# A change to a kernel

A Trainium2 kernel in raw Bass. Each change is traced through the code before it is run; then its result is given, and at the end why.

## The inputs

The reference program's inputs, by name, type and shape:

~~~text
L0_attn_x: float32 [4, 2048, 512]
L0_attn_ln_g: float32 [512]
L0_attn_ln_b: float32 [512]
L0_attn_W_qkv: float32 [512, 1536]
L0_attn_b_qkv: float32 [1536]
L0_attn_W_gate: float32 [512, 512]
L0_attn_b_gate: float32 [512]
L0_attn_W_proj: float32 [512, 512]
L0_attn_b_proj: float32 [512]
L0_ffn_U1: float32 [512, 128]
L0_ffn_V1: float32 [128, 2048]
L0_ffn_b1: float32 [2048]
L0_ffn_U2: float32 [2048, 128]
L0_ffn_V2: float32 [128, 512]
L0_ffn_b2: float32 [512]
~~~

## The kernel

This version passes the check below. Parts that the changes do not touch are left out, as marked.

~~~python
import concourse.bass as bass
from concourse import mybir
from contextlib import ExitStack
F32 = mybir.dt.float32
F32R = mybir.dt.float32r
ALU = mybir.AluOpType
ACT = mybir.ActivationFunctionType
AX = mybir.AxisListType
P = 128
BATCHES = 4
SEQ = 2048
DM = 512
HEAD = 32
DFF = 2048
RANK = 128
KT = DM // P
HPG = P // HEAD
FT = DFF // P
PAIRS = FT // 2
CHUNKS = BATCHES * SEQ // P
POSITIONS = SEQ // P
GROUP = 2 * P
GROUPS = CHUNKS // 2
EPS = 1e-5
NH = DM // HEAD
class Chunk:
    def __init__(self, p, off):
        self.p, self.off = p, off
        self.slot = off % 4
        self.half = off % 2
        m = 4 * p + off if isinstance(p, int) else None
        self.exists = m is None or 0 <= m < CHUNKS
        self.first = m is not None and m < BATCHES
        self.row = (p + off // 4) * P
    def done(self, per=1, i=1):
        return self.p * (4 * per) + (per * self.off + i)
    def dmas(self):
        return self.p * 16 + 16 * (self.off // 4 + 1)
    def turned(self):
        return self.dmas() - (16 if self.slot == 0 else 0)
class Group:
    def __init__(self, p, off):
        self.p, self.off = p, off
        g = 2 * p + off if isinstance(p, int) else None
        self.exists = g is None or 0 <= g < GROUPS
    def done(self, per=1, i=1):
        return self.p * (2 * per) + (per * self.off + i)
    def chunk(self, a):
        return Chunk(self.p, 2 * self.off + a)
def wait(eng, sem, value):
    if isinstance(value, int) and value <= 0:
        return
    eng.wait_ge(sem, value)
def is_last(p):
    return isinstance(p, int) and p == POSITIONS
def steps(step):
    for p in range(POSITIONS + 1):
        for b in range(BATCHES):
            step(p, b)
def block_kernel(nc, x, ln_g, ln_b, w_qkv, b_qkv, w_gate, b_gate, w_proj, b_proj,
                 u1, v1, b1, u2, v2, b2, x_turned, out, carry_dram, rows_dram):
    ctx = ExitStack()
    with ctx:
        def sb(name, shape, dt=F32):
            return ctx.enter_context(nc.sbuf_tensor(name, shape, dt))
        def sb_over(name, over, shape, dt):
            with nc.sbuf_tensor(name, shape, F32) as first:
                pass
            return first, sb(over, shape, dt)
        def sem(name):
            return ctx.enter_context(nc.semaphore(name))
        wx_hi, wx_lo = sb("wx_hi", [P, KT, 4, DM], F32R), sb("wx_lo", [P, KT, 4, DM], F32R)
        wp_hi, wp_lo = sb("wp_hi", [P, KT, DM], F32R), sb("wp_lo", [P, KT, DM], F32R)
        u1_hi, u1_lo = sb("u1_hi", [P, KT, RANK], F32R), sb("u1_lo", [P, KT, RANK], F32R)
        v1_hi, v1_lo = sb("v1_hi", [P, FT, P], F32R), sb("v1_lo", [P, FT, P], F32R)
        u2_hi, u2_lo = sb("u2_hi", [P, FT, RANK], F32R), sb("u2_lo", [P, FT, RANK], F32R)
        v2_hi, v2_lo = sb("v2_hi", [P, DM], F32R), sb("v2_lo", [P, DM], F32R)
        GATE, KEY, QUERY, VALUE = range(4)
        bias = sb("bias", [P, 4, DM])
# ... lines 80 to 90 left out
        x1s = sb("x1s", [P, 4, DM])
        zs = sb("zs", [P, DM])
        gate = sb("gate", [P, DM])
        keys = sb("keys", [P, 2, DM])
# ... lines 95 to 104 left out
        zt_hi, zt_lo = sb("zt_hi", [P, KT, P], F32R), sb("zt_lo", [P, KT, P], F32R)
        query_t, key_t = sb("query_t", [P, KT, P]), sb("key_t", [P, KT, P])
        ot_hi, ot_lo = sb("ot_hi", [P, KT, P], F32R), sb("ot_lo", [P, KT, P], F32R)
        state = sb("state", [P, BATCHES + 1, KT, HEAD])
        probs = sb("probs", [P, HPG, KT * P])
        x1t_hi, x1t_lo = sb("x1t_hi", [P, KT, GROUP], F32R), sb("x1t_lo", [P, KT, GROUP], F32R)
        pt_hi, pt_lo = sb("pt_hi", [P, GROUP], F32R), sb("pt_lo", [P, GROUP], F32R)
        qt_hi, qt_lo = pt_hi, pt_lo
        SLOTS = 4
# ... lines 114 to 116 left out
        def bank(name):
            return ctx.enter_context(nc.psum_tensor(name, [P, DM], F32))
        scores = ctx.enter_context(nc.psum_tensor("scores", [P, HPG * DM], F32))
        ps_t, ps_c, ps_d, ps_b = (scores[:, j * DM:(j + 1) * DM] for j in range(HPG))
        ps_scores = [ps_t, ps_c, ps_d, ps_b]
        out_cols = scores[:, :].rearrange("p (j n) -> p j n", j=HPG)[:, :, 0:P]
        ps_a = bank("ps_a")
        ps_h = [bank("ps_h0"), bank("ps_h1")]
        ps_q = bank("ps_q")
        def state_of(c, turn=0):
            return state[:, (4 * c.p + c.off + BATCHES * (turn - 1)) % (BATCHES + 1), :, :]
        def state_cols(c):
            return ps_q[:, GROUP + c.half * KT * HEAD:GROUP + (c.half + 1) * KT * HEAD]
        names = """gate_bias vectors_turned cols_ready stage_hi stage_lo stage_bias consts_pool state_zero
            biases late_biases vectors wide bias_ready
            x_stats x_small z_ready xb_ready tz_done zt_hi_ready zt_ready
            gate_done gate_evac gate_sig gate_scale_ready
            key_done key_steps key_ready key_hi_ready key_lo_ready
            query_done query_steps value_done value_ready
            sums_done den_steps tk_done key_t_ready tq_done query_t_ready
            scores_done probs_ready state_done state_ready ot_done ot_hi_ready ot_ready
            y_done x1_steps x1_small z1_ready x1b_ready tx_done x1t_hi_ready x1t_ready
            p_done pt_hi_ready pt_ready h_done h_full_ready h_hi_ready h_lo_ready
            qacc_done qt_hi_ready qt_ready result_done result_ready carry_in""".split()
        s = {n: sem(n) for n in names}
        x_in = [sem(f"x_in{i}") for i in range(4)]
        xt_in = [sem(f"xt_in{i}") for i in range(4)]
        rows_out = [sem(f"rows_out{i}") for i in range(4)]
        rows_in = [sem(f"rows_in{i}") for i in range(4)]
        stored = [sem(f"stored{i}") for i in range(4)]
        carry_out = [sem(f"carry_out{i}") for i in range(4)]
        stage_in = [sem(f"stage_in{i}") for i in range(4 * KT)]
        wq_v = w_qkv.rearrange("(k p) n -> k p n", p=P)
        wg_v = w_gate.rearrange("(k p) n -> k p n", p=P)
        tiles = [(wg_v[k, :, :], wx_hi[:, k, GATE, :], wx_lo[:, k, GATE, :], None, None) for k in range(KT)]
        for group, third in ((KEY, 1), (QUERY, 0), (VALUE, 2)):
            tiles += [(wq_v[k, :, third * DM:(third + 1) * DM], wx_hi[:, k, group, :],
                       wx_lo[:, k, group, :], k, group) for k in range(KT)]
        wp_v = w_proj.rearrange("(f j v) n -> j f v n", f=KT, j=HPG)
        tiles += [(wp_v[k, :, :, :], wp_hi[:, k, :], wp_lo[:, k, :], None, None) for k in range(KT)]
        flat = "p k n -> p (k n)"
        tiles.append((u1.rearrange("(k p) n -> p k n", p=P), u1_hi[:, :, :].rearrange(flat),
                      u1_lo[:, :, :].rearrange(flat), None, None))
        for i in range(FT // 4):
            four = slice(4 * i, 4 * i + 4)
            tiles.append((v1[:, i * DM:(i + 1) * DM], v1_hi[:, four, :].rearrange(flat),
                          v1_lo[:, four, :].rearrange(flat), None, None))
        for i in range(FT // 4):
            four = slice(4 * i, 4 * i + 4)
            tiles.append((u2[i * DM:(i + 1) * DM, :].rearrange("(k p) n -> p k n", p=P),
                          u2_hi[:, four, :].rearrange(flat), u2_lo[:, four, :].rearrange(flat), None, None))
        tiles.append((v2, v2_hi[:, :], v2_lo[:, :], None, None))
        FIRST = 4 * KT
        early_tiles = range(FIRST, FIRST + 3)
        late_tiles = [range(FIRST + 3, FIRST + 9), range(FIRST + 9, FIRST + 12), range(FIRST + 12, len(tiles))]
        RING = 6
        stages = [x1s[:, i, :] for i in range(4)] + [h_full[:, i, :] for i in range(2)]
        stages += [keys[:, i, :] for i in range(2)] + [queries[:, :]]
        stages += [probs[:, i, :] for i in range(1, HPG)] + [values[:, i, :] for i in range(2)]
        stages += [t_[:, :, :].rearrange(flat) for t_ in (query_t, key_t)]
        def stage_of(t):
            return t if t < FIRST else t % RING
        def stage(t):
            return stages[stage_of(t)]
        turned_tiles = range(FIRST, FIRST + KT)
        def tile_landed(eng, t):
            here = [u for u in range(t + 1) if stage_of(u) == stage_of(t)]
            eng.wait_ge(stage_in[stage_of(t)], sum(16 * KT if u in turned_tiles else 16 for u in here))
        with_bias = [t for t, tile in enumerate(tiles) if tile[4] is not None]
        bias_order = [KEY, QUERY, VALUE]
# ... lines 187 to 189 left out
        def _(sp):
            def load_x(c):
                if not c.exists:
                    return
                wait(sp, s["x1_steps"], Chunk(c.p, c.off - 4).done(3, 1))
                sp.dma_start(xs[:, c.slot, :], x[c.slot, bass.ds(c.row, P), :]).then_inc(x_in[c.slot], 16)
                if c.p or c.off:
                    wait(sp, s["zt_ready"], Chunk(c.p, c.off - 2).done())
                    sp.dma_start(xt[:, c.half, :, :].rearrange(flat), x_turned[c.slot, c.row // P, :, :])\
                        .then_inc(xt_in[c.slot], 16)
            def means_out(c):
                if c.exists:
                    sp.wait_ge(s["x_stats"], c.done(2, 2))
                    sp.dma_start(rows_dram[c.slot, :].rearrange("(t a) -> t a", a=1), small[:, c.slot, 2:3])\
                        .then_inc(rows_out[c.slot], 16)
            def means_in(c):
                if c.exists:
                    sp.wait_ge(rows_out[c.slot], c.turned())
                    wait(sp, s["z_ready"], Chunk(c.p, c.off - 2).done())
                    sp.dma_start(rows[:, c.half, :],
                                 rows_dram[c.slot, :].rearrange("(a t) -> a t", a=1).broadcast_to([P, P]))\
                        .then_inc(rows_in[c.slot], 16)
            def store(c):
                sp.wait_ge(s["result_ready"], c.done())
                sp.dma_start(out[c.slot, bass.ds(c.row, P), :], x1s[:, c.slot, :]).then_inc(stored[c.slot], 16)
            at = 0
            for v, k in ((b1, FT), (ln_g, KT), (ln_b, KT)):
# ... lines 217 to 219 left out
            def load_tiles(ts):
                for t in ts:
                    src, slot = tiles[t][0], stage(t)
                    if t >= FIRST:
                        before = t % RING if t < FIRST + RING else t - RING
                        sp.wait_ge(s["stage_lo"], before + 1)
                        used = sum(w <= before for w in with_bias)
                        if used:
                            sp.wait_ge(s["stage_bias"], used)
                    if t in turned_tiles:
                        for f in range(KT):
                            sp.dma_start(slot[f * HEAD:(f + 1) * HEAD, :], src[f, :, :])\
                                .then_inc(stage_in[stage_of(t)], 16)
                        continue
                    dst = slot if len(src.shape) == 2 else slot.rearrange("p (k n) -> p k n", k=src.shape[1])
                    sp.dma_start(dst, src).then_inc(stage_in[stage_of(t)], 16)
            load_x(Chunk(0, 0))
            load_tiles(range(2 * KT))
            load_x(Chunk(0, 1))
            load_tiles(range(2 * KT, FIRST))
            load_x(Chunk(0, 2))
            means_out(Chunk(0, 1))
            load_tiles(range(FIRST, FIRST + 6))
            means_in(Chunk(0, 1))
            def step(p, b):
                if isinstance(p, int) and 4 * p + b < 2:
                    load_tiles((range(FIRST + 6, FIRST + 9), range(FIRST + 9, len(tiles)))[b])
                if b % 2:
                    g = Group(p, (b - 5) // 2)
                    for a in range(2):
                        if g.exists:
                            store(g.chunk(a))
                means_out(Chunk(p, b + 2))
                means_in(Chunk(p, b + 2))
                c = Chunk(p, b)
                if c.exists:
                    sp.wait_ge(s["den_steps"], c.done(6, 2))
                    sp.dma_start(carry_dram[c.slot:c.slot + 1, :], key_sums[P - 1:P, :])\
                        .then_inc(carry_out[c.slot], 16)
                after = Chunk(p, b + 1)
                if after.exists and not after.first:
                    sp.wait_ge(carry_out[c.slot], c.dmas())
                    sp.dma_start(key_sums[:, :], carry_dram[after.slot:after.slot + 1, :].broadcast_to([P, DM]))\
                        .then_inc(s["carry_in"], 16)
                load_x(Chunk(p, b + 3))
            steps(step)
            for i in range(4):
                sp.wait_ge(stored[i], 16 * POSITIONS)
                sp.wait_ge(carry_out[i], 16 * POSITIONS)
        @block.gpsimd
        def _(pool):
            E = nc.gpsimd
            E.memset(causal, 1.0).then_inc(s["consts_pool"], 1)
# ... lines 273 to 285 left out
            def tiny(out_, a, b, op, sem_):
                E.tensor_tensor(out_, a, b, op).then_inc(sem_, 1)
            def small_stats(c):
# ... lines 289 to 291 left out
                pool.wait_ge(s["x_stats"], c.done(2, 2))
                wait(pool, s["value_ready"], Chunk(c.p, c.off - 4).done())
                tiny(r[:, 0:1], var, eps_col[:, :], ALU.add, done)
                pool.wait_ge(done, c.done(5, 1))
# ... lines 296 to 301 left out
            def center(c):
                if not c.exists:
                    return
                mine = xt[:, c.half, :, :]
                pool.wait_ge(xt_in[c.slot], c.turned())
                pool.wait_ge(rows_in[c.slot], c.turned())
                E.tensor_tensor(mine, mine, rows[:, c.half, :].unsqueeze(1).broadcast_to([P, KT, P]),
                                ALU.subtract).then_inc(s["z_ready"], 1)
            def add_bias(c):
                if c.exists:
                    pool.wait_ge(s["x_stats"], c.done(2, 1))
                    if not (c.p or c.off):
                        pool.wait_ge(s["z_ready"], c.done())
                    E.tensor_tensor(xs[:, c.slot, :], xs[:, c.slot, :], bias_proj[:, :], ALU.add)\
                        .then_inc(s["xb_ready"], 1)
# ... lines 317 to 320 left out
            def h_tail(g, i):
                pool.wait_ge(s["h_hi_ready"], g.done(PAIRS, i + 1))
                E.tensor_tensor(h_lo[:, i % SLOTS, :], h_full[:, i % SLOTS, :], h_hi[:, i % SLOTS, :].bitcast(F32),
                                ALU.subtract).then_inc(s["h_lo_ready"], 1)
            def step(p, b):
                n, c, d = Chunk(p, b), Chunk(p, b - 1), Chunk(p, b - 2)
                ffn = Group(p, (b - 3) // 2) if b % 2 else Group(p, (b - 4) // 2)
                pairs = range(4) if b % 2 else range(4, 8)
                if d.exists:
                    pool.wait_ge(s["z1_ready"], d.done())
                    E.tensor_tensor(x1s[:, d.slot, :], x1s[:, d.slot, :], bias_out[:, :], ALU.add)\
                        .then_inc(s["x1b_ready"], 1)
                add_bias(n)
                if n.exists:
                    eps_wide = eps_col[:, :].broadcast_to([P, DM])
                    pool.wait_ge(s["key_steps"], n.done(3, 3))
                    E.tensor_tensor(keys[:, n.half, :], keys[:, n.half, :], eps_wide, ALU.add)\
                        .then_inc(s["key_ready"], 1)
                if n.exists:
                    pool.wait_ge(s["key_hi_ready"], n.done())
                    E.tensor_tensor(key_lo[:, :], keys[:, n.half, :], key_hi[:, :].bitcast(F32),
                                    ALU.subtract).then_inc(s["key_lo_ready"], 1)
                center(Chunk(p, b + 1))
                if ffn.exists and not is_last(p):
                    h_tail(ffn, pairs[0])
                    h_tail(ffn, pairs[1])
                    h_tail(ffn, pairs[2])
                    h_tail(ffn, pairs[3])
                if c.exists:
                    pool.wait_ge(s["x1_steps"], c.done(3, 3))
                    wait(pool, s["z1_ready"], d.done())
                    tiny(small1[:, 0:1], moments1[:, 1:2], eps_col[:, :], ALU.add, s["x1_small"])
                    pool.wait_ge(s["x1_small"], c.done(2, 1))
                    tiny(small1[:, 1:2], small1[:, 0:1], minus_half[:, :], ALU.pow, s["x1_small"])
                small_stats(Chunk(p, b + 2))
            steps(step)
        @block.scalar
        def _(act):
            E = nc.scalar
            act.dma_start(bias[:, GATE, :], b_gate.rearrange("(a n) -> a n", a=1).broadcast_to([P, DM]))\
                .then_inc(s["gate_bias"], 16)
            act.wait_ge(s["vectors_turned"], 1)
            E.activation(cols[:, :], ps_q[:, 0:FT + 2 * KT], ACT.Copy).then_inc(s["cols_ready"], 1)
            act.wait_ge(s["cols_ready"], 1)
            def z_head(c):
                if c.exists:
                    if c.p or c.off:
                        act.wait_ge(s["z_ready"], c.done())
                        act.wait_ge(s["value_done"], Chunk(c.p, c.off - 1).done())
                        turned = xt[:, c.half, :, :].rearrange(flat)
                    else:
                        act.wait_ge(s["tz_done"], c.done())
                        turned = ps_t[:, :]
                    E.activation(zt_hi[:, :, :].rearrange(flat), turned, ACT.Copy).then_inc(s["zt_hi_ready"], 1)
            def tile_heads(ts):
                for t in ts:
                    _, hi, _, k, _ = tiles[t]
                    tile_landed(act, t)
                    scale = 1.0 if k is None else g_cols[:, k:k + 1]
                    E.activation(hi, stage(t), ACT.Copy, scale=scale).then_inc(s["stage_hi"], 1)
            tile_heads(range(KT))
            z_head(Chunk(0, 0))
# ... lines 383 to 387 left out
            tile_heads(range(2 * KT, FIRST))
            act.dma_start(bias_proj[:, :], b_proj.rearrange("(a n) -> a n", a=1).broadcast_to([P, DM]))\
                .then_inc(s["late_biases"], 16)
            act.dma_start(bias_out[:, :], b2.rearrange("(a n) -> a n", a=1).broadcast_to([P, DM]))\
                .then_inc(s["late_biases"], 16)
            def gelu(g, i):
                act.wait_ge(s["h_done"], g.done(PAIRS, i + 1))
                for a in range(2):
                    last = E.activation(h_full[:, i % SLOTS, a * GROUP:(a + 1) * GROUP],
                                        ps_h[i % 2][:, a * GROUP:(a + 1) * GROUP], ACT.Gelu_apprx_tanh,
                                        bias=b1_cols[:, 2 * i + a:2 * i + a + 1])
                last.then_inc(s["h_full_ready"], 1)
            def step(p, b):
                n, c, d = Chunk(p, b), Chunk(p, b - 1), Chunk(p, b - 2)
                ffn = Group(p, (b - 3) // 2) if b % 2 else Group(p, (b - 4) // 2)
                pairs = range(4) if b % 2 else range(4, 8)
                if c.exists:
                    act.wait_ge(s["tq_done"], c.done())
                    E.activation(query_t[:, :, :].rearrange(flat), ps_t[:, :], ACT.Copy)\
                        .then_inc(s["query_t_ready"], 1)
                if n.exists:
                    act.wait_ge(s["gate_evac"], n.done())
                    E.activation(gate[:, :], gate[:, :], ACT.Sigmoid, accum_out=gate_sum[:, :])\
                        .then_inc(s["gate_sig"], 1)
                if isinstance(p, int) and 4 * p + b == 0:
                    tile_heads(early_tiles)
                if d.exists:
                    act.wait_ge(s["tx_done"], d.done())
                    E.activation(x1t_hi[:, :, d.half * P:(d.half + 1) * P],
                                 ps_t[:, :].rearrange("p (k n) -> p k n", k=KT), ACT.Copy)\
                        .then_inc(s["x1t_hi_ready"], 1)
                if c.exists:
                    act.wait_ge(s["tk_done"], c.done())
                    E.activation(key_t[:, :, :].rearrange(flat), ps_t[:, :], ACT.Copy)\
                        .then_inc(s["key_t_ready"], 1)
                if b % 2 and ffn.exists:
                    act.wait_ge(s["p_done"], ffn.done())
                    E.activation(pt_hi[:, :], ps_h[1][:, 0:GROUP], ACT.Copy).then_inc(s["pt_hi_ready"], 1)
                if ffn.exists and b % 2 == 0:
                    gelu(ffn, pairs[0])
                if n.exists:
                    act.wait_ge(s["key_ready"], n.done())
                    E.activation(key_hi[:, :], keys[:, n.half, :], ACT.Copy).then_inc(s["key_hi_ready"], 1)
                if ffn.exists:
                    if b % 2:
                        gelu(ffn, pairs[0])
                    gelu(ffn, pairs[1])
                if c.exists:
                    act.wait_ge(s["ot_done"], c.done())
                    E.activation(ot_hi[:, :, :], out_cols, ACT.Copy)\
                        .then_inc(s["ot_hi_ready"], 1)
                z_head(Chunk(p, b + 1))
                if ffn.exists:
                    gelu(ffn, pairs[2])
                    gelu(ffn, pairs[3])
                    if b % 2 == 0:
                        act.wait_ge(s["qacc_done"], ffn.done())
                        E.activation(qt_hi[:, :], ps_q[:, 0:GROUP], ACT.Copy).then_inc(s["qt_hi_ready"], 1)
                if isinstance(p, int) and 4 * p + b < 3:
                    tile_heads(late_tiles[b])
            steps(step)
        @block.vector
        def _(dve):
            E = nc.vector
            def x_stats_wait(c):
                if c.exists:
                    dve.wait_ge(x_in[c.slot], c.dmas())
                    before = Chunk(c.p, c.off - 4)
                    wait(dve, s["x_small"], before.done(5, 5))
                    if before.exists:
                        wait(dve, rows_out[c.slot], before.turned())
            def x_stats(c):
                if c.exists:
                    E.bn_stats(stats[:, c.slot, :], xs[:, c.slot, :]).then_inc(s["x_stats"], 1)
            def x_moments(c):
                if c.exists:
                    E.bn_aggr(small[:, c.slot, 2:4], stats[:, c.slot, :]).then_inc(s["x_stats"], 1)
            E.memset(state[:, :, :, :].rearrange("p b k n -> p (b k n)"), 0.0).then_inc(s["state_zero"], 1)
            def first_stats(m):
                x_stats_wait(Chunk(0, m))
                x_stats(Chunk(0, m))
                dve.wait_ge(s["x_stats"], 2 * m + 1)
                x_moments(Chunk(0, m))
            first_stats(0)
            dve.wait_ge(s["x_stats"], 2)
            E.tensor_scalar(zs[:, :], xs[:, 0, :], small[:, 0, 2:3], None, ALU.subtract).then_inc(s["z_ready"], 1)
            dve.wait_ge(s["cols_ready"], 1)
            def z_tail(c):
                if c.exists:
                    dve.wait_ge(s["zt_hi_ready"], c.done())
                    turned = xt[:, c.half, :, :].rearrange(flat) if c.p or c.off else ps_t[:, :]
                    E.tensor_tensor(zt_lo[:, :, :].rearrange(flat), turned,
                                    zt_hi[:, :, :].rearrange(flat).bitcast(F32), ALU.subtract)\
                        .then_inc(s["zt_ready"], 1)
            def tile_tails(ts):
                for t in ts:
                    _, hi, lo, k, _ = tiles[t]
                    dve.wait_ge(s["stage_hi"], t + 1)
                    if k is None:
                        E.tensor_tensor(lo, stage(t), hi.bitcast(F32), ALU.subtract)\
                            .then_inc(s["stage_lo"], 1)
                    else:
                        E.scalar_tensor_tensor(out=lo, in0=stage(t), scalar=g_cols[:, k:k + 1],
                                               in1=hi.bitcast(F32), op0=ALU.mult, op1=ALU.subtract)\
                            .then_inc(s["stage_lo"], 1)
# ... lines 493 to 497 left out
            def add_rows(i):
                dve.wait_ge(s["biases"], 16 * 3)
                dve.wait_ge(s["stage_bias"], KT * (i + 1))
                mine = bias[:, bias_order[i], :]
                E.tensor_tensor(mine, bias_banks[i][:, :], mine, ALU.add).then_inc(s["bias_ready"], 1)
                dve.wait_ge(s["bias_ready"], i + 1)
            def squared_relu(n, done, chain, ps, group, dst, between=lambda: None):
                dve.wait_ge(done, n.done())
                E.scalar_tensor_tensor(out=dst, in0=ps[:, :], scalar=small[:, n.slot, 4:5],
                                       in1=bias[:, group, :], op0=ALU.mult, op1=ALU.add).then_inc(chain, 1)
                dve.wait_ge(chain, n.done(3, 1))
                E.scalar_tensor_tensor(out=dst, in0=dst, scalar=gate_scale[:, 1:2], in1=gate[:, :],
                                       op0=ALU.mult, op1=ALU.mult).then_inc(chain, 1)
                between()
                dve.wait_ge(chain, n.done(3, 2))
                E.scalar_tensor_tensor(out=dst, in0=dst, scalar=0.0, in1=dst, op0=ALU.max, op1=ALU.mult)\
                    .then_inc(chain, 1)
            def h_head(g, i, tail=False):
                dve.wait_ge(s["h_full_ready"], g.done(PAIRS, i + 1))
                E.tensor_copy(h_hi[:, i % SLOTS, :], h_full[:, i % SLOTS, :]).then_inc(s["h_hi_ready"], 1)
                if tail:
                    dve.wait_ge(s["h_hi_ready"], g.done(PAIRS, i + 1))
                    dve.wait_ge(s["h_lo_ready"], g.done(PAIRS, i))
                    E.tensor_tensor(h_lo[:, i % SLOTS, :], h_full[:, i % SLOTS, :], h_hi[:, i % SLOTS, :].bitcast(F32),
                                    ALU.subtract).then_inc(s["h_lo_ready"], 1)
            def step(p, b):
# ... lines 524 to 527 left out
                def x1t_tail():
                    if d.exists:
                        dve.wait_ge(s["x1t_hi_ready"], d.done())
                        part = slice(d.half * P, (d.half + 1) * P)
                        E.tensor_tensor(x1t_lo[:, :, part], ps_t[:, :].rearrange("p (k n) -> p k n", k=KT),
                                        x1t_hi[:, :, part].bitcast(F32), ALU.subtract).then_inc(s["x1t_ready"], 1)
                if n.exists:
                    dve.wait_ge(s["gate_done"], n.done())
# ... lines 536 to 547 left out
                    dve.wait_ge(s["x_small"], n.done(5, 5))
                    if not c.exists:
                        add_rows(0)
                    squared_relu(n, s["key_done"], s["key_steps"], ps_b, KEY, keys[:, n.half, :],
                                 x1t_tail)
                else:
                    x1t_tail()
                if b % 2:
                    g = Group(p, (b - 5) // 2)
                    for a in range(2):
                        if g.exists:
                            r = g.chunk(a)
                            ps = (ps_c, ps_d)[a]
                            dve.wait_ge(s["result_done"], g.done(2, a + 1))
                            dve.wait_ge(s["x1b_ready"], r.done())
                            E.tensor_tensor(x1s[:, r.slot, :], ps[:, :], x1s[:, r.slot, :], ALU.add)\
                                .then_inc(s["result_ready"], 1)
                if n.exists:
                    if c.exists:
                        dve.wait_ge(s["tq_done"], c.done())
                    else:
                        add_rows(1)
                    squared_relu(n, s["query_done"], s["query_steps"], ps_a, QUERY, queries[:, :])
                if b % 2 and ffn.exists:
                    dve.wait_ge(s["pt_hi_ready"], ffn.done())
                    E.tensor_tensor(pt_lo[:, :], ps_h[1][:, 0:GROUP], pt_hi[:, :].bitcast(F32), ALU.subtract)\
                        .then_inc(s["pt_ready"], 1)
                if c.exists:
                    dve.wait_ge(s["scores_done"], c.done())
                    blocks = HPG * KT
                    E.tensor_tensor(probs[:, :, :].rearrange("p j (k t) -> p (j k) t", k=KT),
                                    scores[:, :].rearrange("p (g t) -> p g t", g=blocks),
                                    causal.unsqueeze(1).broadcast_to([P, blocks, P]), ALU.mult)\
                        .then_inc(s["probs_ready"], 1)
                if ffn.exists and b % 2 == 0:
                    h_head(ffn, pairs[0], finishing)
                    h_head(ffn, pairs[1], finishing)
                if n.exists:
                    if not c.exists:
                        add_rows(2)
                    dve.wait_ge(s["value_done"], n.done())
                    E.scalar_tensor_tensor(out=values[:, n.half, :], in0=ps_a[:, :],
                                           scalar=small[:, n.slot, 4:5], in1=bias[:, VALUE, :],
                                           op0=ALU.mult, op1=ALU.add).then_inc(s["value_ready"], 1)
                if isinstance(p, int) and 4 * p + b == 0:
                    tile_tails(early_tiles)
# ... lines 594 to 601 left out
                if c.exists:
                    dve.wait_ge(s["state_done"], c.done())
                    E.tensor_tensor(state_of(c, 1).rearrange(flat), state_cols(c), state_of(c).rearrange(flat),
                                    ALU.add).then_inc(s["state_ready"], 1)
                if ffn.exists and b % 2:
# ... lines 607 to 615 left out
                if n.exists:
                    den_steps = s["den_steps"]
                    dve.wait_ge(s["sums_done"], n.done())
                    if c.exists:
                        dve.wait_ge(carry_out[c.slot], c.dmas())
                    if n.first:
                        E.tensor_copy(key_sums[:, :], ps_a[:, :]).then_inc(den_steps, 1)
                    else:
                        dve.wait_ge(s["carry_in"], Chunk(n.p, n.off - 4).done(16, 16))
                        E.tensor_tensor(key_sums[:, :], ps_a[:, :], key_sums[:, :], ALU.add).then_inc(den_steps, 1)
                    dve.wait_ge(den_steps, n.done(6, 1))
                    dve.wait_ge(s["query_steps"], n.done(3, 3))
                    E.scalar_tensor_tensor(out=gate[:, :], in0=queries[:, :], scalar=EPS, in1=key_sums[:, :],
                                           op0=ALU.add, op1=ALU.mult).then_inc(den_steps, 1)
                    dve.wait_ge(den_steps, n.done(6, 2))
                    E.tensor_reduce(den[:, 0, :], gate[:, :].rearrange("p (h d) -> p h d", d=HEAD), AX.X,
                                    ALU.add).then_inc(den_steps, 1)
                    dve.wait_ge(den_steps, n.done(6, 3))
                    E.tensor_scalar(den[:, 1, :], den[:, 0, :], EPS, None, ALU.add).then_inc(den_steps, 1)
                    dve.wait_ge(den_steps, n.done(6, 4))
                    E.reciprocal(den[:, 2, :], den[:, 1, :]).then_inc(den_steps, 1)
                    dve.wait_ge(den_steps, n.done(6, 5))
                    by_head = queries[:, :].rearrange("p (h d) -> p h d", d=HEAD)
                    E.scalar_tensor_tensor(out=by_head, in0=by_head, scalar=EPS,
                                           in1=den[:, 2, :].unsqueeze(2).broadcast_to([P, NH, HEAD]),
                                           op0=ALU.add, op1=ALU.mult).then_inc(den_steps, 1)
                if c.exists:
                    dve.wait_ge(s["y_done"], c.done())
                    dve.wait_ge(s["xb_ready"], c.done())
                    before = Chunk(c.p, c.off - 4)
                    if before.exists:
                        dve.wait_ge(stored[c.slot], before.dmas())
                    E.tensor_tensor(x1s[:, c.slot, :], ps_b[:, :], xs[:, c.slot, :], ALU.add)\
                        .then_inc(s["x1_steps"], 1)
                    dve.wait_ge(s["x1_steps"], c.done(3, 1))
                    E.bn_stats(stats1[:, :], x1s[:, c.slot, :]).then_inc(s["x1_steps"], 1)
                    dve.wait_ge(s["x1_steps"], c.done(3, 2))
                    wait(dve, s["x1_small"], d.done(2, 2))
                    E.bn_aggr(moments1[:, :], stats1[:, :]).then_inc(s["x1_steps"], 1)
                    dve.wait_ge(s["x1_small"], c.done(2, 2))
                    if d.exists:
                        dve.wait_ge(s["tx_done"], d.done())
                    elif not c.p and not c.off:
                        dve.wait_ge(s["tz_done"], 1)
                    E.tensor_scalar(zs[:, :], x1s[:, c.slot, :], moments1[:, 0:1], small1[:, 1:2],
                                    ALU.subtract, ALU.mult).then_inc(s["z1_ready"], 1)
                if ffn.exists and b % 2 == 0:
                    dve.wait_ge(s["qt_hi_ready"], ffn.done())
                    E.tensor_tensor(qt_lo[:, :], ps_q[:, 0:GROUP], qt_hi[:, :].bitcast(F32), ALU.subtract)\
                        .then_inc(s["qt_ready"], 1)
                if isinstance(p, int) and 4 * p + b < 3:
                    tile_tails(late_tiles[b])
            steps(step)
        @block.tensor
        def _(pe):
            E = nc.tensor
            def product(ps, weights, moving, start=True, stop=True):
                last = len(weights) - 1
                for i, ((wh, wl), (mh, ml)) in enumerate(zip(weights, moving)):
                    E.matmul(ps, wh, mh, start=start and i == 0, stop=False)
                    E.matmul(ps, wh, ml, start=False, stop=False)
                    mm = E.matmul(ps, wl, mh, start=False, stop=stop and i == last)
                return mm
            def transpose4(src, done):
                for k in range(KT):
                    mm = E.transpose(ps_t[:, k * P:(k + 1) * P], src[:, k * P:(k + 1) * P], ident[:, :])
                mm.then_inc(done, 1)
            def project(group, ps, done):
                product(ps[:, :], [(zt_hi[:, k, :], zt_lo[:, k, :]) for k in range(KT)],
                        [(wx_hi[:, k, group, :], wx_lo[:, k, group, :]) for k in range(KT)]).then_inc(done, 1)
# ... lines 686 to 689 left out
            def bias_products(i):
                if i == 0:
                    pe.wait_ge(s["wide"], KT)
                for t in with_bias[KT * i:KT * (i + 1)]:
                    k = tiles[t][3]
                    tile_landed(pe, t)
                    E.matmul(bias_banks[i][:, :], lnb_wide[:, k, :], stage(t), start=k == 0, stop=k == KT - 1)\
                        .then_inc(s["stage_bias"], 1)
            pe.wait_ge(s["z_ready"], 1)
            transpose4(zs, s["tz_done"])
            def h_pair(g, i):
                if i == 0:
                    pe.wait_ge(s["pt_ready"], g.done())
                if i >= 2:
                    pe.wait_ge(s["h_full_ready"], g.done(PAIRS, i - 1))
                else:
                    wait(pe, s["h_full_ready"], Group(g.p, g.off - 1).done(PAIRS, PAIRS - 1 + i))
                for a in range(2):
                    j = 2 * i + a
                    mm = product(ps_h[i % 2][:, a * GROUP:(a + 1) * GROUP], [(v1_hi[:, j, :], v1_lo[:, j, :])],
                                 [(pt_hi[:, :], pt_lo[:, :])])
                mm.then_inc(s["h_done"], 1)
            def q_pair(g, i):
                pe.wait_ge(s["h_lo_ready"], g.done(PAIRS, i + 1))
                if i == 0:
                    wait(pe, s["qt_ready"], Group(g.p, g.off - 1).done())
                cols = [slice(a * GROUP, (a + 1) * GROUP) for a in range(2)]
                mm = product(ps_q[:, 0:GROUP], [(u2_hi[:, 2 * i + a, :], u2_lo[:, 2 * i + a, :]) for a in range(2)],
                             [(h_hi[:, i % SLOTS, q], h_lo[:, i % SLOTS, q]) for q in cols],
                             start=i == 0, stop=i == PAIRS - 1)
                if i == PAIRS - 1:
                    mm.then_inc(s["qacc_done"], 1)
            def step(p, b):
# ... lines 723 to 726 left out
                if n.exists:
                    pe.wait_ge(s["zt_ready"], n.done())
                    if c.exists:
                        pe.wait_ge(s["den_steps"], c.done(6, 1))
                    else:
                        pe.wait_ge(s["stage_lo"], KT)
# ... lines 733 to 736 left out
                if c.exists:
                    pe.wait_ge(s["den_steps"], c.done(6, 6))
                    if d.exists:
                        pe.wait_ge(s["probs_ready"], d.done())
                    transpose4(queries, s["tq_done"])
                if n.exists:
                    if d.exists:
                        pe.wait_ge(s["x1_steps"], d.done(3, 1))
                    project(KEY, ps_b, s["key_done"])
                    if not c.exists:
                        bias_products(1)
                        pe.wait_ge(s["stage_lo"], 3 * KT)
                if d.exists:
                    pe.wait_ge(s["z1_ready"], d.done())
                    if c.exists:
                        pe.wait_ge(s["query_t_ready"], c.done())
                    else:
                        pe.wait_ge(s["probs_ready"], d.done())
                    transpose4(zs, s["tx_done"])
                if result is not None and result.exists:
                    pe.wait_ge(s["qt_ready"], result.done())
                    for a in range(2):
                        cols = slice(a * P, (a + 1) * P)
                        ps = (ps_c, ps_d)[a]
                        product(ps[:, :], [(qt_hi[:, cols], qt_lo[:, cols])], [(v2_hi[:, :], v2_lo[:, :])])\
                            .then_inc(s["result_done"], 1)
                if n.exists:
                    pe.wait_ge(s["gate_evac"], n.done())
                    project(QUERY, ps_a, s["query_done"])
                if c.exists:
                    if d.exists:
                        pe.wait_ge(s["x1t_ready"], d.done())
                    else:
                        pe.wait_ge(s["query_t_ready"], c.done())
                    pe.wait_ge(s["key_ready"], c.done())
                    transpose4(keys[:, c.half, :], s["tk_done"])
                if b % 2 and ffn.exists:
                    if isinstance(p, int) and p == 0:
                        pe.wait_ge(s["stage_lo"], len(tiles))
                    pe.wait_ge(s["x1t_ready"], d.done())
                    wait(pe, s["h_full_ready"], Group(ffn.p, ffn.off - 1).done(PAIRS, PAIRS))
                    product(ps_h[1][:, 0:GROUP], [(u1_hi[:, k, :], u1_lo[:, k, :]) for k in range(KT)],
                            [(x1t_hi[:, k, :], x1t_lo[:, k, :]) for k in range(KT)]).then_inc(s["p_done"], 1)
                if ffn.exists and b % 2 == 0:
                    h_pair(ffn, pairs[0])
                    h_pair(ffn, pairs[1])
                if c.exists:
                    if n.exists:
                        pe.wait_ge(s["key_steps"], n.done(3, 1))
                    elif d.exists:
                        pe.wait_ge(s["x1_steps"], d.done(3, 1))
                    pe.wait_ge(s["key_t_ready"], c.done())
                    if result is not None and result.exists:
                        pe.wait_ge(s["result_ready"], result.chunk(1).done())
                    for ft in range(KT):
                        for j in range(HPG):
                            rows = slice(HEAD * j, HEAD * (j + 1))
                            mm = E.matmul(ps_scores[j][:, ft * P:(ft + 1) * P], key_t[rows, ft, :],
                                          query_t[rows, ft, :], start=True, stop=True,
                                          tile_position=(HEAD * j, 0))
                    mm.then_inc(s["scores_done"], 1)
                if n.exists:
                    if not c.exists:
                        bias_products(2)
                        pe.wait_ge(s["stage_lo"], FIRST)
                    pe.wait_ge(s["query_steps"], n.done(3, 1))
                    project(VALUE, ps_a, s["value_done"])
                if ffn.exists and b % 2:
                    h_pair(ffn, pairs[0])
                    h_pair(ffn, pairs[1])
                if c.exists:
                    pe.wait_ge(s["value_ready"], c.done())
                    for ft in range(KT):
                        for j in range(HPG):
                            cols = slice(ft * P + HEAD * j, ft * P + HEAD * (j + 1))
                            mm = E.matmul(state_cols(c)[HEAD * j:HEAD * (j + 1), ft * HEAD:(ft + 1) * HEAD],
                                          keys[:, c.half, cols], values[:, c.half, cols],
                                          start=ft == 0 and (b % 2 == 1 or not ffn.exists), stop=True,
                                          tile_position=(0, HEAD * j), skip_group_check=True)
                    mm.then_inc(s["state_done"], 1)
                    pe.wait_ge(s["probs_ready"], c.done())
                    if not c.first:
                        pe.wait_ge(s["state_ready"], Chunk(c.p, c.off - 4).done())
                        for ft in range(KT):
# ... lines 821 to 834 left out
                if n.exists:
# ... lines 836 to 838 left out
                    E.matmul(ps_a[:, :], causal_r[:, :], key_lo[:, :], start=False, stop=True)\
                        .then_inc(s["sums_done"], 1)
                if ffn.exists:
                    h_pair(ffn, pairs[2])
# ... lines 843 to 855 left out
_INS = ['L0_attn_x', 'L0_attn_ln_g', 'L0_attn_ln_b', 'L0_attn_W_qkv', 'L0_attn_b_qkv', 'L0_attn_W_gate',
        'L0_attn_b_gate', 'L0_attn_W_proj', 'L0_attn_b_proj', 'L0_ffn_U1', 'L0_ffn_V1', 'L0_ffn_b1',
        'L0_ffn_U2', 'L0_ffn_V2', 'L0_ffn_b2']
def kernel(**inputs):
    import numpy as _np
    import concourse.bacc as _bacc
    from concourse import mybir as _mybir
    from concourse.bass_utils import run_bass_kernel_spmd as _run
    nc = _bacc.Bacc("TRN2", target_bir_lowering=False, num_devices=1, dynamic_dma_scratch_size=64)
    arrays, args = {}, []
    for name in _INS:
        a = _np.ascontiguousarray(inputs[name])
        arrays[name] = a
        args.append(nc.dram_tensor(name, a.shape, _mybir.dt.from_np(a.dtype), kind="ExternalInput").ap())
    x = arrays["L0_attn_x"].reshape(BATCHES, POSITIONS, P, KT, P)
    arrays["x_turned"] = _np.ascontiguousarray(x.transpose(0, 1, 4, 3, 2)).reshape(BATCHES, POSITIONS, P, DM)
    args.append(nc.dram_tensor("x_turned", (BATCHES, POSITIONS, P, DM), _mybir.dt.float32, kind="ExternalInput").ap())
    out = nc.dram_tensor("out", (BATCHES, SEQ, DM), _mybir.dt.float32, kind="ExternalOutput").ap()
    carry_dram = nc.dram_tensor("carry_rows", (BATCHES, DM), _mybir.dt.float32, kind="Internal").ap()
    rows_dram = nc.dram_tensor("turned_rows", (BATCHES, P), _mybir.dt.float32, kind="Internal").ap()
    block_kernel(nc, *args, out, carry_dram, rows_dram)
    r = _run(nc, [arrays], core_ids=[0])
    return r.results[0]["out"]
~~~

## The check

Each version is built for the chip and then run in the instruction-level simulator with its race detector on. The run must end, and the outputs must be finite and agree with the reference within bounds. A version can fail by a data race, a semaphore race, a deadlock, NaN or inf, wrong values, a read of memory that it has not written, or a refusal by the build. The simulator fills memory that was never written with NaN and refuses most reads of bytes that still belong to an earlier tile.

## Change 1, to the kernel above

~~~diff
--- before.py
+++ after.py
@@ -58,7 +58,7 @@
         for b in range(BATCHES):
             step(p, b)
 def block_kernel(nc, x, ln_g, ln_b, w_qkv, b_qkv, w_gate, b_gate, w_proj, b_proj,
-                 u1, v1, b1, u2, v2, b2, x_turned, out, carry_dram, rows_dram):
+                 u1, v1, b1, u2, v2, b2, x_turned, out, carry_dram, rows_dram, blocks_dram):
     ctx = ExitStack()
     with ctx:
         def sb(name, shape, dt=F32):
@@ -133,7 +133,7 @@
             gate_done gate_evac gate_sig gate_scale_ready
             key_done key_steps key_ready key_hi_ready key_lo_ready
             query_done query_steps value_done value_ready
-            sums_done den_steps tk_done key_t_ready tq_done query_t_ready
+            sums_done den_steps blocks_ready blocks_out tq_done query_t_ready
             scores_done probs_ready state_done state_ready ot_done ot_hi_ready ot_ready
             y_done x1_steps x1_small z1_ready x1b_ready tx_done x1t_hi_ready x1t_ready
             p_done pt_hi_ready pt_ready h_done h_full_ready h_hi_ready h_lo_ready
@@ -141,6 +141,7 @@
         s = {n: sem(n) for n in names}
         x_in = [sem(f"x_in{i}") for i in range(4)]
         xt_in = [sem(f"xt_in{i}") for i in range(4)]
+        key_t_in = [sem(f"key_t_in{j}") for j in range(HPG)]
         rows_out = [sem(f"rows_out{i}") for i in range(4)]
         rows_in = [sem(f"rows_in{i}") for i in range(4)]
         stored = [sem(f"stored{i}") for i in range(4)]
@@ -249,9 +250,22 @@
                     for a in range(2):
                         if g.exists:
                             store(g.chunk(a))
+                c = Chunk(p, b)
+                if c.exists:
+                    sp.wait_ge(s["blocks_ready"], c.done())
+                    for j in range(HPG):
+                        wait(sp, key_t_in[j], Chunk(p, b - 1).done(16, 16))
+                    sp.dma_start(blocks_dram, zs[:, :]).then_inc(s["blocks_out"], 16)
                 means_out(Chunk(p, b + 2))
+                if c.exists:
+                    sp.wait_ge(s["blocks_out"], c.done(16, 16))
+                    if Chunk(p, b - 1).exists:
+                        sp.wait_ge(s["scores_done"], Chunk(p, b - 1).done())
+                    for j in range(HPG):
+                        sp.dma_start(key_t[j * HEAD:(j + 1) * HEAD, :, :].rearrange("d f (a t) -> d f a t", t=HEAD),
+                                     blocks_dram.rearrange("(a d) (f j t) -> j d f a t", d=HEAD, f=KT, t=HEAD)[j])\
+                            .then_inc(key_t_in[j], 16)
                 means_in(Chunk(p, b + 2))
-                c = Chunk(p, b)
                 if c.exists:
                     sp.wait_ge(s["den_steps"], c.done(6, 2))
                     sp.dma_start(carry_dram[c.slot:c.slot + 1, :], key_sums[P - 1:P, :])\
@@ -416,10 +430,6 @@
                     E.activation(x1t_hi[:, :, d.half * P:(d.half + 1) * P],
                                  ps_t[:, :].rearrange("p (k n) -> p k n", k=KT), ACT.Copy)\
                         .then_inc(s["x1t_hi_ready"], 1)
-                if c.exists:
-                    act.wait_ge(s["tk_done"], c.done())
-                    E.activation(key_t[:, :, :].rearrange(flat), ps_t[:, :], ACT.Copy)\
-                        .then_inc(s["key_t_ready"], 1)
                 if b % 2 and ffn.exists:
                     act.wait_ge(s["p_done"], ffn.done())
                     E.activation(pt_hi[:, :], ps_h[1][:, 0:GROUP], ACT.Copy).then_inc(s["pt_hi_ready"], 1)
@@ -572,6 +582,15 @@
                     dve.wait_ge(s["pt_hi_ready"], ffn.done())
                     E.tensor_tensor(pt_lo[:, :], ps_h[1][:, 0:GROUP], pt_hi[:, :].bitcast(F32), ALU.subtract)\
                         .then_inc(s["pt_ready"], 1)
+                if n.exists:
+                    dve.wait_ge(s["key_ready"], n.done())
+                    if d.exists:
+                        dve.wait_ge(s["tx_done"], d.done())
+                    elif c.exists:
+                        dve.wait_ge(s["blocks_out"], c.done(16, 16))
+                    else:
+                        dve.wait_ge(s["tz_done"], 1)
+                    E.transpose(zs[:, :], keys[:, n.half, :]).then_inc(s["blocks_ready"], 1)
                 if c.exists:
                     dve.wait_ge(s["scores_done"], c.done())
                     blocks = HPG * KT
@@ -657,6 +676,8 @@
                         dve.wait_ge(s["tx_done"], d.done())
                     elif not c.p and not c.off:
                         dve.wait_ge(s["tz_done"], 1)
+                    if n.exists:
+                        dve.wait_ge(s["blocks_out"], n.done(16, 16))
                     E.tensor_scalar(zs[:, :], x1s[:, c.slot, :], moments1[:, 0:1], small1[:, 1:2],
                                     ALU.subtract, ALU.mult).then_inc(s["z1_ready"], 1)
                 if ffn.exists and b % 2 == 0:
@@ -763,13 +784,6 @@
                 if n.exists:
                     pe.wait_ge(s["gate_evac"], n.done())
                     project(QUERY, ps_a, s["query_done"])
-                if c.exists:
-                    if d.exists:
-                        pe.wait_ge(s["x1t_ready"], d.done())
-                    else:
-                        pe.wait_ge(s["query_t_ready"], c.done())
-                    pe.wait_ge(s["key_ready"], c.done())
-                    transpose4(keys[:, c.half, :], s["tk_done"])
                 if b % 2 and ffn.exists:
                     if isinstance(p, int) and p == 0:
                         pe.wait_ge(s["stage_lo"], len(tiles))
@@ -785,7 +799,11 @@
                         pe.wait_ge(s["key_steps"], n.done(3, 1))
                     elif d.exists:
                         pe.wait_ge(s["x1_steps"], d.done(3, 1))
-                    pe.wait_ge(s["key_t_ready"], c.done())
+                    for j in range(HPG):
+                        pe.wait_ge(key_t_in[j], c.done(16, 16))
+                    pe.wait_ge(s["query_t_ready"], c.done())
+                    if d.exists:
+                        pe.wait_ge(s["x1t_ready"], d.done())
                     if result is not None and result.exists:
                         pe.wait_ge(s["result_ready"], result.chunk(1).done())
                     for ft in range(KT):
@@ -872,7 +890,8 @@
     args.append(nc.dram_tensor("x_turned", (BATCHES, POSITIONS, P, DM), _mybir.dt.float32, kind="ExternalInput").ap())
     out = nc.dram_tensor("out", (BATCHES, SEQ, DM), _mybir.dt.float32, kind="ExternalOutput").ap()
     carry_dram = nc.dram_tensor("carry_rows", (BATCHES, DM), _mybir.dt.float32, kind="Internal").ap()
+    blocks_dram = nc.dram_tensor("key_blocks", (P, DM), _mybir.dt.float32, kind="Internal").ap()
     rows_dram = nc.dram_tensor("turned_rows", (BATCHES, P), _mybir.dt.float32, kind="Internal").ap()
-    block_kernel(nc, *args, out, carry_dram, rows_dram)
+    block_kernel(nc, *args, out, carry_dram, rows_dram, blocks_dram)
     r = _run(nc, [arrays], core_ids=[0])
     return r.results[0]["out"]
~~~

### Trace

1. The diff, hunk by hunk.
 - Signature and `kernel`: new DRAM tensor `blocks_dram` [128, 512] F32, named `key_blocks`.
 - Names: `tk_done` and `key_t_ready` go; `blocks_ready`, `blocks_out` and four `key_t_in[j]` come.
 - SP step: `zs` to `blocks_dram`, then four DMAs into `key_t[32j:32j+32]`; `c` is defined earlier.
 - ACT: the copy of `ps_t` into `key_t` goes.
 - DVE: `E.transpose(zs, keys[:, n.half, :])` comes before the probs product; one more wait precedes the z1 write.
 - PE: `transpose4(keys…, tk_done)` goes with its waits; the scores get waits on `key_t_in`, `query_t_ready` and `x1t_ready`.

2. Values. Channel = 128f+32j+d and token = 32a+t. The Trainium skill says the Vector transpose works on independent 32×32 blocks. So `zs[32a+d, 128f+32j+t] = keys[32a+t, 128f+32j+d]`. The view `"(a d) (f j t) -> j d f a t"` sends that to `key_t[32j+d, f, 32a+t]`. The removed path gave `key_t[p, k, token] = keys[token, 128k+p]` with p=32j+d and k=f. The two are equal. Example: token 37, channel 170: a=1, t=5, f=1, j=1, d=10; row 42, column 37 on both paths.

3. Operands. The transpose is F32, SBUF to SBUF, [128, 512] each, with one input. Each DMA destination takes its partitions from dim 0 (d, 32 rows), and f, a, t stay inside the row. The source is DRAM with steps 512, 128, 16384, 1; the last dim is contiguous, in 128-byte runs. Descriptors are 32·16=512 per DMA, far below 65,535 per engine. Both sides have shape (32, 4, 4, 32). Whether the builder accepts the four dims on the source is not shown by any printed line; it stays as a residual risk. Semaphores: 68 names, 24 in the six groups of four, 16 stage ones, plus 4 = 112, under the 256 on the core, of which some are reserved.

4. Is `zs` safe on DVE? In the steps, writers are the transpose of n and z1 of c; readers are PE `transpose4(zs, tx_done)` and the new SP DMA.
 - b=0: waits `tz_done` 1, so the first PE read is over.
 - b=1: d is absent, c exists, waits `blocks_out` 16. The z1 write of chunk 0 then waits `tz_done` and `blocks_out` 32.
 - b=2: waits `tx_done` 1, which follows z1 of chunk 0; the earlier DMA read of chunk 1 was covered by that 32. z1 of chunk 1 waits `blocks_out` 48.
 - p=16, b=0: n is absent, no transpose; z1 of chunk 63 waits `tx_done` 63.
 Every writer follows the last reader and the last writer, the same-engine pair included.

5. Is `keys` final when transposed? Pool's add of eps signals `key_ready`, and DVE waits `key_ready` n.done(). The next write of that half is two steps later, after z1 has waited `blocks_out` for chunk n, so the transpose has completed.

6. `blocks_dram`. Chunk m is written after `wait(sp, key_t_in[j], Chunk(p, b-1).done(16, 16))`: for p=0, b=0 the value is 0 and skipped; b=1 gives 16; p=5, b=0 gives 320, which is 20 chunks of 16. So the four earlier reads have landed. The reads follow `sp.wait_ge(s["blocks_out"], c.done(16, 16))`, so the write has landed. That wait is needed, since the skill says DMAs on one queue are not ordered. Each semaphore has at most one DMA in flight, so partial counts cannot mix.

7. `key_t` after the first write. SP waits `scores_done` of chunk b-1 before overwriting, and PE waits all four `key_t_in` before reading. Closed for b≥1.

8. Chunk 0 is different: there is no `scores_done` wait, and `key_t` is also `stages[15]`, the staging area of tile 15 (VALUE, k=3). The write moved from ACT step 1 to SP step 0. Readers of that stage are the ACT head, the DVE tail and PE `bias_products(2)`. Does something hold SP back? In step 0 SP first runs `load_tiles(range(FIRST + 6, FIRST + 9))`. For t=22, before=16: it waits `stage_lo` 17, and `used` counts tiles 4..15, giving `stage_bias` 12. `stage_lo` 17 covers tail 15, which itself waited `stage_hi` 16; `stage_bias` 12 covers the PE read of tile 15. All three readers and the tile's own landing precede the new DMA. Closed.

9. Could that same placement deadlock? `stage_lo` 19 (t=24) comes from `tile_tails(early_tiles)` in DVE step 0, after the transpose and value evacuation. The transpose waits only `key_ready` 1 and `tz_done`, neither of which needs SP step 0. In step 1 SP loads 25..29, needing `stage_lo` up to 24; tails 19..24 end DVE step 0, and tiles 22..24 were issued before SP's block wait. No cycle.

10. Middle trip, p=5, b=1. SP's stores wait `result_ready`, which DVE signals before the transpose. `blocks_ready`(n) needs `tx_done`(d); PE gets there with z1 from step b-1 and `query_t_ready`(c). SP then waits `scores_done`(c): PE needs `key_t_in`(c), issued in SP step b-1, `key_steps`(n), `x1t_ready`(d) and `result_ready`, all earlier than DVE's wait for scores. `means_in(b+2)` is delayed until then, but its user is `center` in Pool step b+1. `carry_in` for n was issued in SP step b-1. The x_stats placement on DVE is partly left out; its input was loaded by SP in an earlier step. No cycle appears.

11. Waits lost with the removed blocks. PE's `key_ready`(c) protected the state matmul's read of `keys`; now `key_t_in`(c) follows `blocks_out`, `blocks_ready` and DVE's `key_ready` wait. ACT's and DVE's reads of bank `ps_t` before scores are covered by `query_t_ready`(c) and `x1t_ready`(d); with d absent only the query copy is there. `query_t`'s next ACT write waits `tq_done`, which follows the previous scores, as PE matmuls complete in program order per the skill. ACT's write of `key_hi` follows `tq_done`(c), which follows the preceding sums matmuls. At p=16, b=0 d=62 exists, `x1t_tail` runs in the else branch, and the scores wait is met.

12. Weighing. No data race, semaphore mixture, cycle or wrong index was found. The riskiest access is the step 0 DMA into `key_t` over tile 15's stage, closed by the `stage_bias` and `stage_lo` waits in `load_tiles`. The remaining doubt is a builder refusal of the four-dim DMA, then a left-out line that used a removed semaphore. The forecast is a pass.

Verdict before the run: it passes the check (chance of passing: 71 in 100).

### Result

The version passed the check.

## Why change 1 passed

A near version failed with a data race:

~~~text
RaceCondition: Single-core race (core 0)
WRITE(zs) without proper synchronization with prior op READ(zs) that updates blocks_out to 16, but this WRITE only waited on blocks_out >= 0. The prior op is SDMA packets on HWDGE queue of SP (qSPDynamicHW) engines 0,1,2,3,4,5,6,7,8,9,10,11,12,13,14,15 (#47 on engine 0).
Prior Instruction I-117 :  SP DMACopy wait:S[blocks_ready]>=1 out=[dt.float32@key_blocks_set:[[512, 128], [1, 512]]] in=[dt.float32@zs_set:[[512, 128], [1, 512]]] queue=qSPDynamicHW mode=Copy oob_is_err=True cce_op=AluOpType.bypass single_packet=False ant_dge_precooked=True  update:S[blocks_out]+=16
[cut]
~~~

From that version to this one:

~~~diff
--- before.py
+++ after.py
@@ -587,5 +587,7 @@
                     if d.exists:
                         dve.wait_ge(s["tx_done"], d.done())
-                    elif not c.exists:
+                    elif c.exists:
+                        dve.wait_ge(s["blocks_out"], c.done(16, 16))
+                    else:
                         dve.wait_ge(s["tz_done"], 1)
                     E.transpose(zs[:, :], keys[:, n.half, :]).then_inc(s["blocks_ready"], 1)
~~~

The easiest place to break is chunk 1's transpose, the second transpose to write `zs`. Chunk 0's transpose signals `blocks_ready`, and SP then reads `zs` with `sp.dma_start(blocks_dram, zs[:, :]).then_inc(s["blocks_out"], 16)`. From chunk 2 on, the z1 write of the step before has already waited `s["blocks_out"], n.done(16, 16)` for the chunk last transposed, and `tx_done` covers PE's read of z1. In the first step `c` does not exist, so no z1 write runs and that wait is skipped.

At p=0, b=1, `d` is absent and `c` exists. Only `elif c.exists:` with `dve.wait_ge(s["blocks_out"], c.done(16, 16))`, value 16, holds the transpose until the DMA has read chunk 0's blocks.

The near version had `elif not c.exists:` there, so this trip waited on nothing for `zs`. Its message fits: the prior READ is the DMA into `key_blocks` that waited `blocks_ready` >= 1 and updates `blocks_out` to 16, while the WRITE "only waited on blocks_out >= 0". The cut message does not name the writer. The branch that the repair adds acts only in this trip and the repaired version passes, so the writer is chunk 1's transpose. The rule, from the message and matched by the DMA skill page, is that a DMA's use of a buffer ends for another engine at its full completion count.

On a chip. No chip run of this version is shown, and a pass in the simulator leaves that open.

The trace in hindsight. The forecast was right. Step 4 decided it: its b=1 line, "d is absent, c exists, waits `blocks_out` 16", is the order whose absence the near version's race shows.
Step 3 is false: "68 names" should be 67, and the total "= 112" should be 111, with 24, 16 and 4 for the rest; still under the 256 on the core, of which some are reserved.
Step 12 named the first DMA into `key_t` as riskiest; the near version broke at `zs`. Step 8's recount holds: `stage_lo` 17, `stage_bias` 12.
The result settles for this check the doubt about the four-dim DMA, and the doubt about a left-out use of a removed semaphore. Step 10's `x_stats` placement rested partly on left-out lines.

To carry over. When a buffer gains a DMA reader and a second writer, list each write in the first trips and find its wait on that DMA's completion; a wait inside a write that the first trip skips protects nothing there.
